# A change to a kernel

A Trainium2 kernel in raw Bass for eight cores. Each change is traced through the code before it is run; then its result is given, and at the end why.

## The inputs

From the reference program:

~~~python
kernel_name = 'mk_adj_seq_d4_adj_r2_3fea8d'
~~~

The reference program's inputs, by name, type and shape, before any split over the cores:

~~~text
x: float32 [8, 1024, 256]
adj: int32 [8, 1024, 1024]
L0_gnn_ln1_g: float32 [256]
L0_gnn_ln1_b: float32 [256]
L0_gnn_ln2_g: float32 [256]
L0_gnn_ln2_b: float32 [256]
L0_gnn_wq: float32 [256, 256]
L0_gnn_bq: float32 [256]
L0_gnn_wk: float32 [256, 256]
L0_gnn_bk: float32 [256]
L0_gnn_wv: float32 [256, 256]
L0_gnn_bv: float32 [256]
L0_gnn_wo: float32 [256, 256]
L0_gnn_bo: float32 [256]
L0_gnn_w1: float32 [256, 1024]
L0_gnn_b1: float32 [1024]
L0_gnn_w2: float32 [1024, 256]
L0_gnn_b2: float32 [256]
L1_gnn_W: float32 [512, 256]
L1_gnn_b: float32 [256]
L1_gnn_gamma: float32 [256]
L1_gnn_beta: float32 [256]
L2_gnn_Wq: float32 [256, 256]
L2_gnn_Wk: float32 [256, 256]
L2_gnn_Wv: float32 [256, 256]
L2_gnn_Wo: float32 [256, 256]
L2_gnn_bo: float32 [256]
L2_gnn_gamma: float32 [256]
L2_gnn_beta: float32 [256]
L3_gnn_Wq: float32 [2, 128, 256]
L3_gnn_bq: float32 [2, 128]
L3_gnn_Wk: float32 [2, 128, 256]
L3_gnn_bk: float32 [2, 128]
L3_gnn_Wc: float32 [2, 256, 256]
L3_gnn_ln_g: float32 [2, 256]
L3_gnn_ln_b: float32 [2, 256]
~~~

## The kernel

This version passes the check below. Parts that the changes do not touch are left out, as marked.

~~~python
import concourse.bass as bass
from concourse import mybir
from contextlib import ExitStack
F32 = mybir.dt.float32
F32R = mybir.dt.float32r
I32 = mybir.dt.int32
ALU = mybir.AluOpType
ACT = mybir.ActivationFunctionType
P = 128
D = 256
DC = D // P
BIG = 1.0e30
EPS = 1.0e-5
TURNED_BEFORE = 6
DV = D + 2
class Preload:
    def __init__(self, nc, ctx, N, w1, w2, w_fold, w_dir, gamma, beta, b1, b2):
        self.mask = ctx.enter_context(nc.sbuf_tensor("mask", [P, N // P, N], F32))
        flat = self.mask[:].rearrange("p t n -> p (t n)")
        self.places = [flat[:, i * DC * N:(i + 1) * DC * N] for i in range(4)]
        self.sources = (w1, w2, w_fold, w_dir)
        self.loaded = nc.alloc_semaphore(name="preloaded")
        self.rows = (gamma, beta, b1, b2)
        self.count = 16 * (3 + len(w_fold) + len(self.rows))
        self.col = ctx.enter_context(nc.sbuf_tensor("mlp_col", [P, 2, DC], F32))
        self.b1_col = ctx.enter_context(nc.sbuf_tensor("mlp_b1_col", [P, b1.shape[0] // P], F32))
        self.b2_row = ctx.enter_context(nc.sbuf_tensor("mlp_b2_row", [P, D], F32))
        self.w1, self.w2 = (place[:, 0:w.shape[0] // P * w.shape[1]].rearrange("p (c n) -> p c n", n=w.shape[1])
                            for place, w in zip(self.places, (w1, w2)))
        self.w_fold = [self.places[2][:, i * DC * D:(i + 1) * DC * D].rearrange("p (c n) -> p c n", n=D) for i in range(len(w_fold))]
        self.w_dir = self.places[3][:, 0:2 * DC * D].rearrange("p (j c n) -> p j c n", j=2, c=DC)
# ... lines 32 to 43 left out
class FirstNorm:
    def __init__(self, nc, ctx, x, z, tiles):
        def sb(name, shape):
            return ctx.enter_context(nc.sbuf_tensor(f"first_{name}", shape, F32))
        self.x, self.z, self.tiles = x, z, tiles
        self.stats, self.mean_var, self.c = sb("stats", [P, tiles, 6]), sb("mean_var", [P, tiles, 2]), sb("c", [P, 4, tiles])
        self.stats_part, self.stats_done, self.c_part, self.c_done, self.z_done = (
            nc.alloc_semaphore(name=f"first_{n}") for n in ("stats_part", "stats_done", "c_part", "c_done", "z_done"))
    def statistics(self, dve, t):
        dve.bn_stats(self.stats[:, t, :], self.x[:, t, :]).then_inc(self.stats_part, 1)
    def aggregate(self, dve):
        dve.wait_ge(self.stats_part, self.tiles)
        for t in range(self.tiles):
            dve.bn_aggr(self.mean_var[:, t, :], self.stats[:, t, :]).then_inc(self.stats_done, 1)
    def constants(self, pool, small):
        half, minus, eps = (small[:, k:k + 1].to_broadcast([P, self.tiles]) for k in range(3))
        pool.wait_ge(self.stats_done, self.tiles)
# ... lines 61 to 71 left out
class AttentionWeights:
    def __init__(self, nc, ctx, tag, wq, wk, wv, wo, bq, bk, bo, gamma, beta, score_scale, preload=None):
        def sb(name, shape, dt=F32):
            return ctx.enter_context(nc.sbuf_tensor(f"{tag}_{name}", shape, dt))
# ... lines 76 to 78 left out
        self.preload = preload
# ... lines 80 to 89 left out
        self.w_in, self.w_ps, self.w_part = (nc.alloc_semaphore(name=f"{tag}_{n}") for n in ("w_in", "w_ps", "w_part"))
# ... lines 91 to 93 left out
    def sync(self, sp):
        for raw, w in [] if self.preload else zip(self.raw, self.sources):
            sp.dma_start(raw[:], w.rearrange("(c p) n -> p c n", p=P)).then_inc(self.w_in, 16)
        sp.dma_start(self.gamma_row[:], self.gamma.partition_broadcast(P)).then_inc(self.w_in, 16)
        sp.dma_start(self.beta_row[:], self.beta.partition_broadcast(P)).then_inc(self.w_in, 16)
        if self.folded:
            sp.dma_start(self.bo_row[:], self.bo.partition_broadcast(P)).then_inc(self.w_in, 16)
        else:
            sp.dma_start(self.bqk[:, 0:1], self.bq.rearrange("(p o) -> p o", o=1)).then_inc(self.w_in, 16)
            sp.dma_start(self.bqk[:, 1:2], self.bk.rearrange("(p o) -> p o", o=1)).then_inc(self.w_in, 16)
    def fold(self, pe, j, m, banks):
# ... lines 105 to 109 left out
    def vector(self, dve, piece, banks=None):
        if piece == 0:
            dve.wait_ge(self.w_in, 16 * self.loads)
            if self.folded:
                for j in range(2):
                    dve.wait_ge(self.w_ps, j + 1)
                    dve.tensor_scalar(self.w_fold[j][:], banks[j][:].rearrange("p (c n) -> p c n", c=DC),
                                      self.score_scale if j == 0 else 1.0, None, ALU.mult).then_inc(self.w_part, 1)
            else:
                dve.tensor_scalar(self.raw[0][:], self.raw[0][:], self.score_scale, None, ALU.mult).then_inc(self.w_part, 1)
                dve.tensor_scalar(self.bqk[:, 0:1], self.bqk[:, 0:1], self.score_scale, None, ALU.mult).then_inc(self.w_part, 1)
        else:
            pairs = ([(self.w_fold[0], self.wq), (self.w_fold[1], self.wv)] if self.folded else
                     [(self.raw[0], self.wq), (self.raw[1], self.wk), (self.raw[2], self.wv)])
            full, (hi, lo) = pairs[piece - 1]
            dve.wait_ge(self.w_part, 2 * piece)
# ... lines 126 to 132 stand in the diff
    RING = 3
    QC = [DC if w.folded else 1 for w in weights]
    order = []
    for w, qc in zip(weights, QC):
# ... lines 137 to 143 stand in the diff
        return base[l] + max([i + 1 for i, f in enumerate(order[l]) if f[:len(kind)] == kind], default=0)
    def normed_by(g):
        return g // T * (T - 1) + min(g % T + 1, T - 1)
    with nc.cleanup_on_exit(), ExitStack() as ctx:
        def sb(name, shape, dt=F32):
            return ctx.enter_context(nc.sbuf_tensor(f"att_{name}", shape, dt))
        def pb(name, shape):
            return ctx.enter_context(nc.psum_tensor(f"att_{name}", shape, F32))
        def sem(name):
            return nc.alloc_semaphore(name=f"att_{name}")
# ... lines 154 to 157 left out
        kT = [(xT_hi, xT_lo) if w.folded else k_own for w in weights]
# ... lines 159 to 163 left out
        has_key = [sb(f"has_key{j}", [P, 1]) for j in range(2)]
        inv = sb("inv", [P, 2])
# ... lines 166 to 176 stand in the diff
        (proj_full, proj_hi, proj_lo, ones_made, score_full, bias_used, shifted, turned, exp_done, prob_high, prob_low_1,
         prob_low_2, out_full, out_read, has_key_made, inv_made, stats_part, stats_done, rstd_part, rstd_done, normed, new_part,
         new_done, res_biased, last_part, last_done) = (sem(n) for n in names.split())
        block = ctx.enter_context(nc.Block())
        xs = [x_in, x_other]
# ... lines 182 to 187 stand in the diff
            for t in range(T):
                if t < T - 1:
                    sp.wait_ge(new_done, normed_by(G - T + t))
                else:
                    sp.wait_ge(last_done, L)
                sp.dma_start(out_t[t], xs[L % 2][:, t, :]).then_inc(stored, 16)
            sp.wait_ge(stored, 16 * T)
        @block.gpsimd
        def _(pool):
# ... lines 197 to 216 left out
            def affine(g):
                l, t = divmod(g, T)
                w, new = weights[l], xs[(l + 1) % 2][:, t, :]
                pool.wait_ge(normed, normed_by(g))
# ... lines 221 to 226 stand in the diff
                    pool.tensor_tensor(xs[l % 2][:], xs[l % 2][:], w.bo_row[:].unsqueeze(1).to_broadcast([P, T, D]), ALU.add)\
                        .then_inc(res_biased, 1)
# ... lines 229 to 235 left out
        @block.scalar
        def _(act):
# ... lines 238 to 244 stand in the diff
                    dst, src = xT_hi[:, :, 2 * j * P:(2 * j + 2) * P], ps.rearrange("p (c n) -> p c n", c=DC)
                elif kind[0] == "Q":
                    dst, src, bias = qT_hi[:, kind[2], s], ps, 0.0 if w.folded else w.bqk[:, 0:1]
                elif kind[0] == "K":
                    dst, src, bias = kT[l][0][:, 0, s], ps, w.bqk[:, 1:2]
                else:
                    dst, src = v_hi[:, 2 * j:2 * j + 2, 0:D], ps.rearrange("p (t n) -> p t n", n=D)
                act.activation(dst, src, ACT.Identity, bias=bias).then_inc(proj_hi, 1)
            def exps(g):
                for h in range(2):
                    half = slice(h * T // 2, (h + 1) * T // 2)
                    act.wait_ge(turned, 2 * g + h + 1)
                    if g >= 2 and h == 0:
                        act.wait_ge(out_full, g - 1)
                    act.activation(prob[g % 2][:, half, :], ps_t[:, h * HALF:(h + 1) * HALF].rearrange("p (t n) -> p t n", n=P),
# ... lines 260 to 264 left out
            def normalise(g):
                l, t = divmod(g, T)
# ... lines 267 to 272 stand in the diff
                exps(l * T)
                end = (l + 1) * T
# ... lines 275 to 281 left out
        @block.tensor
        def _(pe):
            def three(out, l_hi, l_lo, r_hi, r_lo, n, last):
                pe.matmul(out, l_hi, r_hi, start=(n == 0), stop=False)
                pe.matmul(out, l_hi, r_lo, start=False, stop=False)
# ... lines 287 to 295 stand in the diff
                if kind[0] == "X":
                    if l > 0:
# ... lines 298 to 303 stand in the diff
                                              xs[l % 2][:, 2 * j + r, c * P:(c + 1) * P], ident[:])
# ... lines 305 to 310 stand in the diff
                            mm = three(ps[:, r * D:(r + 1) * D], xT_hi[:, c, ts], xT_lo[:, c, ts], w.wv[0][:, c, :],
                                       w.wv[1][:, c, :], c, DC - 1)
                else:
                    if not w.folded:
                        pe.wait_ge(w.w_part, w.steps)
                    if 4 * j + 2 >= TURNED_BEFORE or l > 0:
                        pe.wait_ge(proj_lo, place(l, ("X", 2 * j + 1)))
                    matrix = w.wq if kind[0] == "Q" else w.wk
# ... lines 319 to 322 left out
            def scores(g):
                l, t = divmod(g, T)
                if t == 0:
                    pe.wait_ge(proj_lo, max(place(l, kind) for kind in (("X",), ("K",), ("Q", 0))))
# ... lines 327 to 335 left out
            def turn(g):
                if g % T == 0:
                    pe.wait_ge(proj_lo, base[g // T + 1])
# ... lines 339 to 345 left out
            def weigh(g):
                if g == 0:
                    pe.wait_ge(ones_made, 3)
                else:
                    pe.wait_ge(out_read, g)
                for k in range(T):
                    if k == 0:
                        pe.wait_ge(prob_low_1, g + 1)
                    elif k == T // 2 or k == 3 * T // 4:
                        pe.wait_ge(prob_low_2, 2 * g + 4 * k // T - 1)
# ... lines 356 to 361 stand in the diff
                    fill(l, i)
                scores(first)
                fill(l, len(order[l]) - 1)
                scores(first + 1)
                turn(first)
                for g in range(first, end):
# ... lines 368 to 371 left out
                    if g >= end - EARLY and l + 1 < L:
                        fill(l + 1, g - end + EARLY)
# ... lines 374 to 379 stand in the diff
            inverses = 0
# ... lines 381 to 387 stand in the diff
                    s = slice(2 * j * P, (2 * j + 2) * P)
                    dst, src, hi = xT_lo[:, :, s], ps.rearrange("p (c n) -> p c n", c=DC), xT_hi[:, :, s]
                elif kind[0] == "Q":
                    dst, src, hi = qT_lo[:, kind[2], s], ps, qT_hi[:, kind[2], s]
                    bias = None if w.folded else w.bqk[:, 0:1]
                elif kind[0] == "K":
                    dst, src, hi, bias = kT[l][1][:, 0, s], ps, kT[l][0][:, 0, s], w.bqk[:, 1:2]
# ... lines 395 to 397 left out
                if bias is None:
                    dve.tensor_tensor(dst, src, hi.bitcast(F32), ALU.subtract).then_inc(proj_lo, 1)
                else:
                    dve.scalar_tensor_tensor(dst, src, bias, hi.bitcast(F32), ALU.add, ALU.subtract).then_inc(proj_lo, 1)
# ... lines 402 to 415 left out
            def finish(g):
                nonlocal inverses
                l, t = divmod(g, T)
                dve.wait_ge(out_full, g + 1)
                dve.reciprocal(inv[:, 0:1], ps_o[:, D:D + 1]).then_inc(inv_made, 1)
# ... lines 421 to 433 left out
                dve.scalar_tensor_tensor(y[g % 2][:], ps_o[:, 0:D], iv, xs[l % 2][:, t, :], ALU.mult, ALU.add).then_inc(out_read, 1)
            def statistics(g):
                dve.wait_ge(out_read, g + 1)
# ... lines 437 to 450 left out
            for l in range(L):
# ... lines 452 to 458 left out
                for g in range(first, end):
# ... lines 460 to 473 left out
                    if l == 0 and g < weights[1].pieces:
                        for w in weights[1:]:
# ... lines 476 to 478 left out
def make_mask(dve, mask, t):
    return dve.tensor_scalar(mask[:, t, :], mask[:, t, :].bitcast(I32), 0.0, -BIG, ALU.is_equal, ALU.mult)
# ... lines 481 to 486 stand in the diff
    NP = XB + YB
# ... lines 488 to 494 stand in the diff
            return ctx.enter_context(nc.psum_tensor(f"{tag}_{name}", shape, F32))
        def sem(name):
            return nc.alloc_semaphore(name=f"{tag}_{name}")
        w_hi, w_lo = w_parts
        bias_row, gamma_row, beta_row = sb("bias_row", [P, D]), sb("gamma_row", [P, D]), sb("beta_row", [P, D])
        ident, small = consts
# ... lines 501 to 510 left out
        ring = [pb(f"ring{i}", [P, HALF]) for i in range(RING)]
        ps_o = [pb(f"ps_o{i}", [P, 2, HALF]) for i in range(2)]
        names = ("rows_in kind_const_made ones_made proj_full proj_hi proj_lo kind1_made kind2_part kind2_made out_full out_read "
                 "fin_part stats_done rstd_part rstd_done normed new_part new_done mask_made")
        (rows_in, kind_const_made, ones_made, proj_full, proj_hi, proj_lo, kind1_made, kind2_part, kind2_made, out_full, out_read,
         fin_part, stats_done, rstd_part, rstd_done, normed, new_part, new_done, mask_made) = (sem(n) for n in names.split())
# ... lines 517 to 523 stand in the diff
                return ps.rearrange("p (j n) -> p j n", j=2), y_hi[:, n - XB, :, 0:D], y_lo[:, n - XB, :, 0:D]
            if n >= NP + NEXT:
                kind, j = PROJECTED_BEFORE[n - NP - NEXT][0], PROJECTED_BEFORE[n - NP - NEXT][-1]
                if kind == "Q":
                    return ps, nextQ[0][:, j, 0:HALF], nextQ[1][:, j, 0:HALF]
                return ps.rearrange("p (t n) -> p t n", n=D), nextV[0][:, 2 * j:2 * j + 2, 0:D], nextV[1][:, 2 * j:2 * j + 2, 0:D]
# ... lines 530 to 537 stand in the diff
                sp.dma_start(adj_sb[t % 2][:], adjT[0, t]).then_inc(adj_in[t % 2], 16)
            load_adj(0)
            load_adj(1)
            sp.dma_start(mask[:, EARLY_MASKS:T, :].bitcast(I32), adj_t[:, EARLY_MASKS:T, :]).then_inc(mask_in, 16)
            for t in range(T - 2):
# ... lines 543 to 550 stand in the diff
                pool.tensor_tensor(ln_c[:, 0:1], mean_var[:, 1:2], small[:, 2:3], ALU.add).then_inc(rstd_part, 1)
                pool.wait_ge(rstd_part, 3 * t + 1)
                pool.tensor_tensor(ln_c[:, 1:2], ln_c[:, 0:1], small[:, 0:1], ALU.pow).then_inc(rstd_part, 1)
                pool.wait_ge(rstd_part, 3 * t + 2)
                pool.tensor_tensor(ln_c[:, 3:4], mean_var[:, 0:1], ln_c[:, 1:2], ALU.mult).then_inc(rstd_part, 1)
                pool.wait_ge(rstd_part, 3 * t + 3)
                pool.tensor_tensor(ln_c[:, 2:3], ln_c[:, 3:4], small[:, 1:2], ALU.mult).then_inc(rstd_done, 1)
                if t < T - 1:
                    pool.wait_ge(normed, t + 1)
# ... lines 560 to 567 stand in the diff
                act.activation(hi, ps, ACT.Identity).then_inc(proj_hi, 1)
            def make_kind2(t):
                j = t % 2
# ... lines 571 to 573 left out
                if t >= 2:
                    act.wait_ge(out_full, t - 1)
# ... lines 576 to 586 left out
                normalise(t)
            for i in range(NEXT - 1):
                high(NP + i)
# ... lines 590 to 597 stand in the diff
                return pe.matmul(out, l_lo, r_hi, start=False, stop=(n == last))
            def turn(n, src, i):
                for c in range(DC):
                    for j in range(2):
                        mm = pe.transpose(ring[n % RING][:, (2 * c + j) * P:(2 * c + j + 1) * P],
                                          src[:, 2 * i + j, c * P:(c + 1) * P], ident[:])
                mm.then_inc(proj_full, 1)
            def turn_next(i):
                pe.wait_ge(proj_lo, NP + i - RING + 1)
                pe.wait_ge(new_done, 2 * i + 2)
                turn(NP + i, x_new, i)
            def project_next(n):
                kind, j = PROJECTED_BEFORE[n - NP - NEXT][0], PROJECTED_BEFORE[n - NP - NEXT][-1]
                pe.wait_ge(proj_lo, max(n - RING + 1, NP + 2))
# ... lines 612 to 623 left out
            def aggregate(t):
                j = t % 2
                pe.wait_ge(kind1_made, t + 1)
                if t >= 2:
                    pe.wait_ge(out_read, t - 1)
                for d, kind in ((0, kind1), (1, kind2)):
                    if d == 1:
                        pe.wait_ge(kind2_made, t + 1)
                    for k in range(T):
                        if t == 0 and d == 0:
                            pe.wait_ge(proj_lo, XB + k + 1)
                        pe.matmul(ps_o[j][:, d, 0:DV], kind[j][:, k, :], y_hi[:, k, d, :], start=(k == 0), stop=False)
                        mm = pe.matmul(ps_o[j][:, d, 0:DV], kind[j][:, k, :], y_lo[:, k, d, :], start=False, stop=(k == T - 1))
                mm.then_inc(out_full, 1)
            pe.wait_ge(ones_made, 3)
            for n in range(NP):
                if n >= RING:
                    pe.wait_ge(proj_lo, n - RING + 1)
                if n < XB:
                    turn(n, x_tok, n)
                else:
                    pe.wait_ge(proj_lo, (n - XB) // 2 + 1)
                    s = slice((n - XB) * P, (n - XB + 1) * P)
                    for c in range(DC):
                        mm = three(ring[n % RING][:].rearrange("p (j n) -> p j n", j=2), xT_hi[:, c, s], xT_lo[:, c, s],
# ... lines 649 to 652 left out
            for i in range(NEXT - 1):
                turn_next(i)
            aggregate(T - 1)
# ... lines 656 to 663 stand in the diff
            dve.memset(y_hi[:, :, :, D + 1:DV].bitcast(F32), 0.0).then_inc(ones_made, 1)
            dve.memset(y_lo[:, :, :, D:DV].bitcast(F32), 0.0).then_inc(ones_made, 1)
            def low(n):
                ps, hi, lo = parts_of(n)
                dve.wait_ge(proj_hi, n + 1)
                dve.tensor_tensor(lo, ps, hi.bitcast(F32), ALU.subtract).then_inc(proj_lo, 1)
            def make_kind1(t):
                j = t % 2
                dve.wait_ge(adj_in[j], 16 * (t // 2 + 1))
                if t >= 2:
                    dve.wait_ge(out_full, t - 1)
                dve.tensor_scalar(kind1[j][:], adj_sb[j][:], 1.0, None, ALU.is_equal).then_inc(kind1_made, 1)
            def finish(t):
                j = t % 2
                dve.wait_ge(out_full, t + 1)
                dve.tensor_scalar(cnt[:], ps_o[j][:, :, D:D + 1], TINY, None, ALU.add).then_inc(fin_part, 1)
# ... lines 680 to 682 left out
                dve.scalar_tensor_tensor(mean1[:], ps_o[j][:, 0, 0:D], inv[:, 0, :], bias_row[:], ALU.mult, ALU.add).then_inc(fin_part, 1)
                dve.wait_ge(fin_part, 5 * t + 3)
                dve.scalar_tensor_tensor(mean12[:], ps_o[j][:, 1, 0:D], inv[:, 1, :], mean1[:], ALU.mult, ALU.add).then_inc(fin_part, 1)
# ... lines 686 to 688 left out
                dve.scalar_tensor_tensor(y[:], mean12[:], 0.0, x_tok[:, t, :], ALU.max, ALU.add).then_inc(out_read, 1)
                dve.wait_ge(out_read, t + 1)
# ... lines 691 to 693 left out
            for n in range(NP):
# ... lines 695 to 697 left out
                if n in MASKS_AT:
                    dve.wait_ge(mask_in, 16)
                    make_mask(dve, mask, EARLY_MASKS + MASKS_AT.index(n)).then_inc(mask_made, 1)
            dve.wait_ge(rows_in, 16 * 3)
            for t in range(T):
                if t + 2 < T:
                    make_kind1(t + 2)
                if t == T - 1:
                    for i in range(NEXT - 1):
                        low(NP + i)
# ... lines 708 to 710 left out
            low(NP + NEXT - 1)
            dve.wait_ge(fin_part, 5 * T + 1)
            dve.wait_ge(rstd_part, 3 * T - 1)
# ... lines 714 to 719 stand in the diff
EARLY_TILES = 2
EDGE = 0.1
Q_PARTS, K_PARTS = (0, 0, 1), (0, 1, 0)
PARTS = len(Q_PARTS)
class HeadsBias:
    def __init__(self, nc, ctx, tag, adj, N):
        def sb(name, shape, dt=F32):
            return ctx.enter_context(nc.sbuf_tensor(f"{tag}_{name}", shape, dt))
        self.N = N
        self.adj_t = adj[0].rearrange("(t p) m -> t p m", p=P)
        self.edges = [sb(f"edges{j}", [P, N]) for j in range(2)]
        self.bias = [sb(f"bias{j}", [P, N]) for j in range(2)]
        self.adj_in = [nc.alloc_semaphore(name=f"{tag}_adj_in{j}") for j in range(2)]
        self.mask_made, self.edge_made, self.bias_made = (
            nc.alloc_semaphore(name=f"{tag}_{n}") for n in ("mask_made", "edge_made", "bias_made"))
# ... lines 735 to 753 left out
def heads_project(nc, tag, consts, x_in, x_tok, qT, kT, q_stack, k_stack, qk_in, v, bias, g1, b1, wq, bq, wk, bk, wv, bv, N):
    T = N // P
    HALF = 512
    RING = 7
    SCALE = -float(HD) ** -0.5
    HT = T // 2
# ... lines 760 to 763 left out
    with nc.cleanup_on_exit(), ExitStack() as ctx:
        def sb(name, shape, dt=F32):
            return ctx.enter_context(nc.sbuf_tensor(f"{tag}_{name}", shape, dt))
        def sem(name):
            return nc.alloc_semaphore(name=f"{tag}_{name}")
# ... lines 769 to 783 left out
        ring = [ctx.enter_context(nc.psum_tensor(f"{tag}_ring{i}", [P, HALF], F32)) for i in range(RING)]
# ... lines 785 to 792 left out
        block = ctx.enter_context(nc.Block())
# ... lines 794 to 798 left out
        def _(sp):
            for j in range(XQ):
                part = slice(j * T // XQ, (j + 1) * T // XQ)
                sp.dma_start(x_tok[:, part, :], x_t[:, part, :]).then_inc(x_loaded[j], 16)
                if j == XQ // 2 - 1:
                    sp.dma_start(w_raw[1][:], wk.rearrange("(c p) n -> p c n", p=P)).then_inc(w_in[1], 16)
            for i, w in ((0, wq), (2, wv)):
                sp.dma_start(w_raw[i][:], w.rearrange("(c p) n -> p c n", p=P)).then_inc(w_in[i], 16)
            sp.dma_start(bv_row[:], bv.partition_broadcast(P)).then_inc(bv_in, 16)
            for g in range(2):
                bias.load(sp, g)
            for c in range(DC):
                sp.wait_ge(low, AT["K", c, 1] + 1)
                stack_chunk(sp, k_stack, kT, K_PARTS, qk_in[c], c, slice(0, N))
                sp.wait_ge(low, max(AT["K", c, 1], AT["Q", c, 0]) + 1)
                stack_chunk(sp, q_stack, qT, Q_PARTS, qk_in[c], c, slice(0, EARLY_TILES * P))
        @block.gpsimd
        def _(pool):
            pool.memset(ident[:], 0.0).then_inc(ready, 1)
            for k, value in enumerate((-0.5, -1.0, EPS)):
                pool.memset(small[:, k:k + 1], value).then_inc(ready, 1)
            pool.wait_ge(ready, 4)
            pool.affine_select(out=ident[:], in_=ident[:], compare_op=ALU.not_equal, fill=1.0,
                               base=0, pattern=[[-1, P]], channel_multiplier=1).then_inc(ready, 1)
            for j in range(2):
                half = slice(j * HT, (j + 1) * HT)
                e = [small[:, k:k + 1].to_broadcast([P, HT]) for k in range(3)]
                pool.wait_ge(stats_done, (j + 1) * HT)
                pool.tensor_tensor(ln_c[:, 0, half], mean_var[:, half, 1], e[2], ALU.add).then_inc(rstd_part, 1)
                pool.wait_ge(rstd_part, 3 * j + 1)
                pool.tensor_tensor(ln_c[:, 1, half], ln_c[:, 0, half], e[0], ALU.pow).then_inc(rstd_part, 1)
                pool.wait_ge(rstd_part, 3 * j + 2)
                pool.tensor_tensor(ln_c[:, 3, half], mean_var[:, half, 0], ln_c[:, 1, half], ALU.mult).then_inc(rstd_part, 1)
                pool.wait_ge(rstd_part, 3 * j + 3)
                pool.tensor_tensor(ln_c[:, 2, half], ln_c[:, 3, half], e[1], ALU.mult).then_inc(rstd_done, 1)
            bias.make_bias(pool, 0)
        @block.scalar
        def _(act):
# ... lines 837 to 844 left out
            for n, tile in enumerate(SEQ):
                if tile == ("K", 0, 0):
                    normalise(1)
                if tile[0] == "V":
                    continue
                act.wait_ge(full, n + 1)
                if tile[0] == "X":
                    ts = slice(2 * tile[1] * P, (2 * tile[1] + 2) * P)
                    act.activation(zT_hi[:, :, ts], ring[n % RING][:].rearrange("p (c n) -> p c n", c=DC), ACT.Identity).then_inc(high, 1)
# ... lines 854 to 860 left out
                if tile == ("Q", 1, 0):
# ... lines 862 to 864 left out
        def _(pe):
# ... lines 866 to 891 left out
            for n, tile in enumerate(SEQ):
                kind = tile[0]
                ps = ring[n % RING]
                if n >= RING:
                    pe.wait_ge(low, n - RING + 1)
# ... lines 897 to 916 left out
                else:
# ... lines 918 to 923 left out
                    pe.wait_ge(low, AT["X", 2 * k + 1] + 1)
# ... lines 925 to 930 left out
                if tile == ("X", 3):
# ... lines 932 to 936 left out
        def _(dve):
            def statistics(j):
                tiles = range(j * HT, (j + 1) * HT)
# ... lines 940 to 978 left out
            for n, tile in enumerate(SEQ):
# ... lines 980 to 995 left out
                if tile == ("V", 0):
# ... lines 997 to 1000 left out
                if tile[0] == "V":
                    dve.wait_ge(full, n + 1)
                else:
                    dve.wait_ge(high, n + 1 - sum(done[0] == "V" for done in SEQ[:n]))
                if tile[0] == "X":
# ... lines 1006 to 1008 left out
                elif tile[0] == "V":
# ... lines 1010 to 1021 left out
                if tile == ("Q", 1, 0):
                    bias.make_mask(dve, 0)
class HeadsBuffers:
    def __init__(self, nc, ctx, tag, N):
        def sb(name, shape, dt=F32):
            return ctx.enter_context(nc.sbuf_tensor(f"{tag}_{name}", shape, dt))
        T, NG = N // P, H // GROUP
        self.wo = sb("wo_raw", [P, DC, D]), sb("wo_hi", [P, DC, D], F32R), sb("wo_lo", [P, DC, D], F32R)
        self.bo_row = sb("bo_row", [P, D])
        self.score = [sb(f"score{i}", [P, N]) for i in range(3)]
        self.row_min = [sb(f"row_min{i}", [P, 1]) for i in range(3)]
        self.prob = [sb(f"prob{i}", [P, N]) for i in range(2)]
        self.sums = [sb(f"sums{j}", [P, H]) for j in range(3)]
        self.probT = [sb(f"probT{m}", [P, GROUP, T, P]) for m in range(2)]
        self.outT = sb("outT", [P, NG, P])
        self.inv, self.att = sb("inv", [P, H, 1]), sb("att", [P, H, HD])
        self.attT = sb("attT_hi", [P, DC, P], F32R), sb("attT_lo", [P, DC, P], F32R)
def heads_and_mlp(nc, tag, consts, x_res, x_new, qT, kT, q_stack, k_stack, qk_in, v, bias, buffers, preload, first_norm, wo, bo,
                  fold, w_dir_parts, adj, N):
    T = N // P
    HALF = 512
    NG = H // GROUP
    STEPS = T * H
    LAST = STEPS - 1
    with nc.cleanup_on_exit(), ExitStack() as ctx:
        def sem(name):
            return nc.alloc_semaphore(name=f"{tag}_{name}")
# ... lines 1049 to 1051 left out
        with ExitStack() as banks:
            def pb(name, shape):
                return banks.enter_context(nc.psum_tensor(f"{tag}_{name}", shape, F32))
            ps_s = [pb(f"ps_s{j}", [P, N]) for j in range(2)]
            ps_t = [pb(f"ps_t{i}", [P, HALF]) for i in range(3)]
            ps_o = pb("ps_o", [P, 2, NG, P])
# ... lines 1058 to 1066 left out
        def bank(*use):
            return ps_t[slot_at[use] % len(ps_t)]
# ... lines 1069 to 1072 left out
        block = ctx.enter_context(nc.Block())
        @block.sync
        def _(sp):
            for c in range(DC):
                stack_chunk(sp, q_stack, qT, Q_PARTS, qk_in[DC], c, slice(EARLY_TILES * P, N))
            sp.dma_start(wo_raw[:], wo.rearrange("(c p) n -> p c n", p=P)).then_inc(w_in, 16)
            sp.dma_start(bo_row[:], bo.partition_broadcast(P)).then_inc(w_in, 16)
            for g in range(2, T):
                sp.wait_ge(taken, (g - 1) * H)
                bias.load(sp, g)
            for landed in qk_in:
                sp.wait_ge(landed, 16 * 2 * PARTS)
            preload.load(sp)
            sp.wait_ge(score_full, STEPS)
            mlp.sync(sp)
        @block.gpsimd
        def _(pool):
            bias.make_bias(pool, 1)
            pool.wait_ge(w_in, 16 * 2)
            pool.tensor_tensor(x_res[:], x_res[:], bo_row[:].unsqueeze(1).to_broadcast([P, T, D]), ALU.add).then_inc(res_ready, 1)
            bias.make_bias(pool, 2)
            pool.tensor_copy(wo_hi[:], wo_raw[:]).then_inc(w_part, 1)
            pool.wait_ge(w_part, 1)
            pool.tensor_tensor(wo_lo[:], wo_raw[:], wo_hi[:].bitcast(F32), ALU.subtract).then_inc(w_split, 1)
            for g in range(3, T):
                bias.make_bias(pool, g)
            first_norm.constants(pool, consts[1])
            mlp.gpsimd(pool)
        @block.scalar
        def _(act):
# ... lines 1103 to 1109 left out
            def evacuate(n):
                act.wait_ge(turned, 2 * n + 1)
                act.activation(probT[n // GROUP % 2][:, n % GROUP, 0:T // 2, :],
                               bank("turn", n, 0)[:].rearrange("p (t n) -> p t n", n=P), ACT.Copy).then_inc(evac_a, 1)
# ... lines 1114 to 1143 left out
        def _(pe):
# ... lines 1145 to 1160 left out
            def wait_free(*use):
# ... lines 1162 to 1164 left out
                last = slots[i - len(ps_t)]
                if last[0] == "turn":
                    pe.wait_ge((evac_a, evac_d)[last[2]], last[1] + 1)
                elif last[0] == "raw":
                    pe.wait_ge(att_done, last[1] + 1)
                elif last[0] == "att":
                    pe.wait_ge(attT_low, last[1] + 1)
                else:
                    pe.wait_ge(x_done, last[1] + 1)
# ... lines 1174 to 1234 left out
            pe.wait_ge(preload.loaded, preload.count)
# ... lines 1236 to 1241 left out
        def _(dve):
# ... lines 1243 to 1251 left out
            def evacuate(n):
                dve.wait_ge(turned, 2 * n + 2)
                dve.tensor_copy(probT[n // GROUP % 2][:, n % GROUP, T // 2:T, :],
                                bank("turn", n, 1)[:].rearrange("p (t n) -> p t n", n=P)).then_inc(evac_d, 1)
# ... lines 1256 to 1266 left out
            def add_residual(g):
                dve.wait_ge(wo_full, g + 1)
                dve.wait_ge(res_ready, 1)
                dve.tensor_tensor(x_new[:, g, :], bank("out", g)[:, 0:D], x_res[:, g, :], ALU.add).then_inc(x_done, 1)
# ... lines 1271 to 1303 left out
class FeedForward:
    def __init__(self, nc, ctx, tag, consts, x_tok, x_out, preload, following, w_dir_parts, first_norm, adj, N):
        def sb(name, shape, dt=F32):
            return ctx.enter_context(nc.sbuf_tensor(f"{tag}_{name}", shape, dt))
        def pb(name, shape):
            return ctx.enter_context(nc.psum_tensor(f"{tag}_{name}", shape, F32))
        def sem(name):
            return nc.alloc_semaphore(name=f"{tag}_{name}")
        self.HALF = HALF = 512
        self.CT = CT = HALF // P
        self.NC = N // HALF
        self.preload, self.following, self.w_dir_parts, self.first_norm = preload, following, w_dir_parts, first_norm
# ... lines 1316 to 1329 left out
        self.ps_o = [pb(f"ps_o{i}", [P, HALF]) for i in range(2)]
# ... lines 1331 to 1337 left out
        self.z_done, self.res_done, self.out_full, self.x_done, self.mask_made, self.table_loaded = (
            sem(n) for n in "z_done res_done out_full x_done mask_made table_loaded".split())
        self.mask_in = [sem(f"mask_in{i}") for i in range(EARLY_MASKS // 2)]
    def sync(self, sp):
        self.following.sync(sp)
        for i, (split, count) in enumerate(((self.w1_split, 2), (self.w2_split, 2), (self.following.w_ps, 2))):
            sp.wait_ge(split, count)
            sp.dma_start(self.preload.mask[:, 2 * i:2 * i + 2, :].bitcast(I32), self.adj_t[:, 2 * i:2 * i + 2, :]).then_inc(self.mask_in[i], 16)
    def gpsimd(self, pool):
        CT, ln_c, mean_var = self.CT, self.ln_c, self.mean_var
        half, minus, eps = (self.small[:, k:k + 1].to_broadcast([P, CT]) for k in range(3))
        def norm_consts(c):
            pool.wait_ge(self.stats_done, c * CT)
            pool.tensor_tensor(ln_c[:, 0, :], mean_var[:, :, 1], eps, ALU.add).then_inc(self.rstd_part, 1)
            pool.wait_ge(self.rstd_part, 3 * c - 2)
            pool.tensor_tensor(ln_c[:, 1, :], ln_c[:, 0, :], half, ALU.pow).then_inc(self.rstd_part, 1)
            pool.wait_ge(self.rstd_part, 3 * c - 1)
            pool.tensor_tensor(ln_c[:, 3, :], mean_var[:, :, 0], ln_c[:, 1, :], ALU.mult).then_inc(self.rstd_part, 1)
            pool.wait_ge(self.rstd_part, 3 * c)
            pool.tensor_tensor(ln_c[:, 2, :], ln_c[:, 3, :], minus, ALU.mult).then_inc(self.rstd_done, 1)
        def residual(c):
            if c > 0:
                pool.wait_ge(self.z_done, CT * c)
            pool.tensor_tensor(self.x_c[c], self.x_c[c], self.preload.b2_row[:].unsqueeze(1).to_broadcast([P, CT, D]), ALU.add)\
                .then_inc(self.res_done, 1)
        pool.wait_ge(self.h_low, 1)
        residual(0)
        for c in range(1, self.NC):
            norm_consts(c)
            residual(c)
    def w1_high_part(self, act, k):
        act.wait_ge(self.preload.loaded, self.preload.count)
        act.activation(self.w1[0][:, :, self.w1_half[k]], self.preload.w1[:, :, self.w1_half[k]], ACT.Identity).then_inc(self.w1_high, 1)
    def w2_high_part(self, act, k):
        part = self.w2_half[k]
        act.activation(self.w2[0][:, part, :], self.preload.w2[:, part, :], ACT.Identity).then_inc(self.w2_high, 1)
# ... lines 1374 to 1379 left out
    def scalar(self, act):
# ... lines 1381 to 1383 left out
        for c in range(self.NC):
            for f in range(FT):
# ... lines 1386 to 1389 left out
                act.activation(h[f % 2][:], self.ps_h[f % 2][:], ACT.Gelu, bias=self.preload.b1_col[:, f:f + 1]).then_inc(self.h_gelu, 1)
# ... lines 1391 to 1411 left out
    def tensor(self, pe):
        CT, ps_h, ps_o = self.CT, self.ps_h, self.ps_o
# ... lines 1414 to 1430 left out
        def output(c, t, f):
# ... lines 1432 to 1438 left out
            if f == FT - 1:
                mm.then_inc(self.out_full, 1)
# ... lines 1441 to 1471 left out
    def vector(self, dve):
        CT, NC, h, (h_hi, h_lo) = self.CT, self.NC, self.h, self.h_parts
        stats, mean_var, w_dir_parts, preload = self.stats, self.mean_var, self.w_dir_parts, self.preload
        self.w1_low_part(dve, 1)
        for c in range(NC):
            last = c == NC - 1
# ... lines 1478 to 1495 left out
            for t in range(CT):
# ... lines 1497 to 1499 left out
                dve.wait_ge(self.out_full, CT * c + t + 1)
                dve.tensor_tensor(self.x_new[c][:, t, :], self.ps_o[t % 2][:, 0:D], self.x_c[c][:, t, :], ALU.add).then_inc(self.x_done, 1)
# ... lines 1502 to 1507 left out
                if last and t == 0:
                    dve.tensor_copy(w_dir_parts[0][:], preload.w_dir).then_inc(self.w_part, 1)
                if last and t == 1:
                    dve.wait_ge(self.w_part, 1)
                    dve.tensor_tensor(w_dir_parts[1][:], preload.w_dir, w_dir_parts[0][:].bitcast(F32), ALU.subtract).then_inc(self.w_part, 1)
                if last and 2 * t < EARLY_MASKS:
                    dve.wait_ge(self.mask_in[t], 16)
                    for m in (2 * t, 2 * t + 1):
                        make_mask(dve, preload.mask, m).then_inc(self.mask_made, 1)
def graph_net(nc, x, adj, adj_turned, ln1_g, ln1_b, ln2_g, ln2_b, wq0, bq0, wk0, bk0, wv0, bv0, wo0, bo0, w1, b1, w2, b2,
              w_dir, b_dir, gamma1, beta1, wq2, wk2, wv2, wo2, bo2, gamma2, beta2, wq3, bq3, wk3, bk3, wc3, gamma3, beta3,
              out):
    B, N, _ = x.shape
    out_stored = nc.alloc_semaphore(name="out_stored")
    T = N // P
    L, _, F = wq3.shape
    with ExitStack() as tokens:
        x_a, x_b = (tokens.enter_context(nc.sbuf_tensor(f"x_{n}", [P, T, D], F32)) for n in "ab")
        consts = [tokens.enter_context(nc.sbuf_tensor(n, [P, w], F32)) for n, w in (("ident", P), ("small", 3))]
        preload = Preload(nc, tokens, N, w1, w2, (wq2, wk2, wv2, wo2), w_dir, ln2_g, ln2_b, b1, b2)
        with ExitStack() as heads:
            qT, kT = (preload.parts(i, N) for i in range(2))
# ... lines 1530 to 1533 left out
            bias = HeadsBias(nc, heads, "bias", adj, N)
            first_norm = FirstNorm(nc, heads, x_b, x_a, T // 2)
            heads_project(nc, "proj", consts, x, x_a, qT, kT, q_stack, k_stack, qk_in, v, bias, ln1_g, ln1_b, wq0, bq0, wk0, bk0, wv0, bv0, N)
            buffers = HeadsBuffers(nc, heads, "heads", N)
        fold = AttentionWeights(nc, tokens, "fold_w", wq2, wk2, wv2, wo2, None, None, bo2, gamma2, beta2, float(D) ** -0.5, preload)
        w_dir_parts = [tokens.enter_context(nc.sbuf_tensor(f"w_dir_{part}", [P, 2, DC, D], F32R)) for part in ("hi", "lo")]
        heads_and_mlp(nc, "heads", consts, x_a, x_b, qT, kT, q_stack, k_stack, qk_in, v, bias, buffers, preload, first_norm, wo0, bo0,
# ... lines 1541 to 1550 stand in the diff
            "L2_gnn_Wq", "L2_gnn_Wk", "L2_gnn_Wv", "L2_gnn_Wo", "L2_gnn_bo", "L2_gnn_gamma", "L2_gnn_beta",
            "L3_gnn_Wq", "L3_gnn_bq", "L3_gnn_Wk", "L3_gnn_bk", "L3_gnn_Wc", "L3_gnn_ln_g", "L3_gnn_ln_b"]
def build_program(nc, shapes):
    args = []
    for name, (shape, dtype) in shapes.items():
        args.append(nc.dram_tensor(name, list(shape), dtype, kind="ExternalInput").ap())
    args.append(nc.dram_tensor("out", list(shapes["x"][0]), F32, kind="ExternalOutput").ap())
    graph_net(nc, *args)
def kernel(**inputs):
# ... lines 1560 to 1562 left out
    x, adj = np.asarray(inputs["x"]), np.asarray(inputs["adj"])
    B, N, _ = adj.shape
    adj_turned = adj.reshape(B, N // 128, 128, N // 128, 128).transpose(0, 1, 4, 3, 2)
# ... lines 1566 to 1577 left out
~~~

## The check

Each version is built for the chip and then run in the instruction-level simulator with its race detector on. The run must end, and the outputs must be finite and agree with the reference within bounds. A version can fail by a data race, a semaphore race, a deadlock, NaN or inf, wrong values, a read of memory that it has not written, or a refusal by the build. The simulator fills memory that was never written with NaN and refuses most reads of bytes that still belong to an earlier tile. The race detector takes semaphore waits and drains, with what follows from them, as order. Queue order serves between TensorE's matmuls and transposes, except in the row-tile case below; on another engine it does not order a compute instruction's write after an earlier compute instruction's read, whatever the distance. It also counts as data races, when nothing orders them, two engines on one PSUM bank and 32-partition quadrant, reads included; two matmuls from different row tiles of one tiling mode into one bank and quadrant; and two Pool instructions in which different Q7 cores both read or both write the same 16 partitions, the cores being counted from each operand's start partition. A wait on an engine's compute instruction covers its earlier compute instructions. Most reads of SBUF or PSUM bytes last written under another tensor's name are refused, padding included.

## Change 1, to the kernel above

~~~diff
--- before.py
+++ after.py
@@ -126,7 +126,7 @@
             dve.tensor_copy(hi[:], full[:]).then_inc(self.w_part, 1)
             dve.wait_ge(self.w_part, 2 * piece + 1)
             dve.tensor_tensor(lo[:], full[:], hi[:].bitcast(F32), ALU.subtract).then_inc(self.w_part, 1)
-def attention_layers(nc, consts, x_in, x_other, out, stored, mask, xT, qT, v, weights, N):
+def attention_layers(nc, consts, direction, x_in, x_other, out, stored, mask, xT, qT, v, weights, N):
     T = N // P
     HALF = 512
     L = len(weights)
@@ -137,7 +137,7 @@
         q0, q1 = ([("Q", h, m) for m in range(qc)] for h in range(2))
         k0, k1 = ([("K", h, 0)] * (not w.folded) for h in range(2))
         order.append([("X", 0), ("X", 1), ("X", 2)] + q0 + k0 + [("V", 0), ("V", 1), ("X", 3), ("V", 2)] + k1 + q1 + [("V", 3)])
-    order[0] = [f for f in order[0] if f not in PROJECTED_BEFORE and f not in [("X", i) for i in range(TURNED_BEFORE // 2)]]
+    order[0] = [("V", 1), ("V", 2), ("X", 3), ("Q", 1, 0), ("Q", 1, 1), ("V", 3)]
     base = [sum(len(o) for o in order[:l]) for l in range(L + 1)]
     EARLY = 2
     def place(l, kind):
@@ -166,11 +166,14 @@
         y = [sb(f"y{j}", [P, D]) for j in range(2)]
         stats, mean_var = sb("stats", [P, 6]), [sb(f"mean_var{j}", [P, 2]) for j in range(2)]
         ln_c = [sb(f"ln_c{j}", [P, 4]) for j in range(2)]
-        ps_s = [pb(f"ps_s{j}", [P, N]) for j in range(2)]
+        ps_p = pb("ps_p", [P, HALF])
+        ps_o = pb("ps_o", [P, HALF])
+        ps_s = [pb("ps_s0", [P, N])]
         ps_t = pb("ps_t", [P, N])
-        ps_o = pb("ps_o", [P, HALF])
-        ps_p = pb("ps_p", [P, HALF])
+        ps_s.append(pb("ps_s1", [P, N]))
         ring = [ps_p[:], ps_t[:, 0:HALF], ps_t[:, HALF:2 * HALF]]
+        def bank(l, i):
+            return ring[(base[l] + i + (l == 0)) % RING]
         names = ("proj_full proj_hi proj_lo ones_made score_full bias_used shifted turned exp_done prob_high prob_low_1 "
                  "prob_low_2 out_full out_read has_key_made inv_made stats_part stats_done rstd_part rstd_done normed new_part "
                  "new_done res_biased last_part last_done")
@@ -182,6 +185,8 @@
         G = L * T
         @block.sync
         def _(sp):
+            direction.sync(sp)
+            sp.wait_ge(direction.new_done, T)
             for w in weights[1:]:
                 w.sync(sp)
             out_t = out[0].rearrange("(t p) d -> t p d", p=P)
@@ -221,6 +226,7 @@
                 pool.tensor_tensor(new, new, w.gamma_row[:], ALU.mult).then_inc(new_part, 1)
                 pool.wait_ge(new_part, normed_by(g))
                 pool.tensor_tensor(new, new, w.beta_row[:], ALU.add).then_inc(new_done, 1)
+            direction.gpsimd(pool)
             for l, w in enumerate(weights):
                 if w.folded:
                     pool.wait_ge(proj_full, place(l, ("X",)))
@@ -238,7 +244,7 @@
             def high(l, i):
                 kind, n, w = order[l][i], base[l] + i, weights[l]
                 act.wait_ge(proj_full, n + 1)
-                ps = ring[n % RING]
+                ps = bank(l, i)
                 j, bias = kind[1], 0.0
                 s = slice(j * HALF, (j + 1) * HALF)
                 if kind[0] == "X":
@@ -267,6 +273,7 @@
                 act.wait_ge(rstd_done, g + 1)
                 act.activation(xs[(l + 1) % 2][:, t, :], y[g % 2][:], ACT.Identity, bias=ln_c[g % 2][:, 2:3],
                                scale=ln_c[g % 2][:, 1:2]).then_inc(normed, 1)
+            direction.scalar(act)
             for l in range(L):
                 for i in range(EARLY if l else 0, len(order[l])):
                     high(l, i)
@@ -287,9 +294,11 @@
                 return pe.matmul(out, l_lo, r_hi, start=False, stop=(n == last))
             def fill(l, i):
                 kind, n, w, j = order[l][i], base[l] + i, weights[l], order[l][i][1]
-                ps = ring[n % RING]
+                ps = bank(l, i)
                 if n >= RING:
                     pe.wait_ge(proj_lo, n - RING + 1)
+                elif n == RING - 1:
+                    pe.wait_ge(direction.proj_lo, direction.tiles)
                 if l > 0 and 0 < i < RING:
                     pe.wait_ge(exp_done, 2 * l * T)
                 s = slice(j * HALF, (j + 1) * HALF)
@@ -298,6 +307,8 @@
                         pe.wait_ge(new_done, normed_by((l - 1) * T + 2 * j + 1))
                         if j == T // 2 - 1:
                             pe.wait_ge(last_done, l)
+                    else:
+                        pe.wait_ge(direction.new_done, T)
                     for c in range(DC):
                         for r in range(2):
                             mm = pe.transpose(ps[:, (2 * c + r) * P:(2 * c + r + 1) * P],
@@ -305,6 +316,8 @@
                 elif kind[0] == "V":
                     if 2 * j >= TURNED_BEFORE or l > 0:
                         pe.wait_ge(proj_lo, place(l, ("X", j)))
+                    elif i == 1:
+                        pe.wait_ge(direction.proj_lo, direction.tiles - len(PROJECTED_BEFORE))
                     for r in range(2):
                         ts = slice((2 * j + r) * P, (2 * j + r + 1) * P)
                         for c in range(DC):
@@ -356,6 +369,8 @@
                     mm = three(ps_o[:, 0:DV], prob_hi[g % 2][:, k, :], prob_lo[g % 2][:, k, :], v_hi[:, k, :], v_lo[:, k, :],
                                k, T - 1)
                 mm.then_inc(out_full, 1)
+            direction.tensor(pe)
+            pe.wait_ge(direction.out_read, T - 1)
             for l in range(L):
                 first, end = l * T, (l + 1) * T
                 for i in range(EARLY if l else 0, len(order[l]) - 1):
@@ -374,6 +389,7 @@
                     weigh(g)
         @block.vector
         def _(dve):
+            direction.vector(dve)
             dve.memset(v_hi[:, :, D:D + 1].bitcast(F32), 1.0).then_inc(ones_made, 1)
             dve.memset(v_hi[:, :, D + 1:DV].bitcast(F32), 0.0).then_inc(ones_made, 1)
             dve.memset(v_lo[:, :, D:DV].bitcast(F32), 0.0).then_inc(ones_made, 1)
@@ -381,7 +397,7 @@
             def low(l, i):
                 kind, n, w = order[l][i], base[l] + i, weights[l]
                 dve.wait_ge(proj_hi, n + 1)
-                ps = ring[n % RING]
+                ps = bank(l, i)
                 j, bias = kind[1], None
                 s = slice(j * HALF, (j + 1) * HALF)
                 if kind[0] == "X":
@@ -481,6 +497,10 @@
 KINDS_AT = (7, 9)
 MASKS_AT = (8, 10)
 PROJECTED_BEFORE = [("Q", 0, 0), ("Q", 0, 1), ("V", 0)]
+class Direction:
+    def __init__(self, sync, gpsimd, scalar, tensor, vector, out_full, out_read, proj_lo, new_done, tiles):
+        self.sync, self.gpsimd, self.scalar, self.tensor, self.vector = sync, gpsimd, scalar, tensor, vector
+        self.out_full, self.out_read, self.proj_lo, self.new_done, self.tiles = out_full, out_read, proj_lo, new_done, tiles
 def direction_layer(nc, tag, consts, nextT, nextQ, nextV, following, x_tok, x_new, adj, mask, adjT, w_parts, bias, gamma, beta, N):
     T = N // P
     XB, YB = T // 2, T
@@ -488,7 +508,7 @@
     RING = 4
     HALF = 512
     NEXT = TURNED_BEFORE // 2
-    with nc.cleanup_on_exit(), ExitStack() as ctx:
+    with ExitStack() as ctx:
         def sb(name, shape, dt=F32):
             return ctx.enter_context(nc.sbuf_tensor(f"{tag}_{name}", shape, dt))
         def pb(name, shape):
@@ -517,7 +537,6 @@
         adj_in = [sem(f"adj_in{j}") for j in range(2)]
         mask_in = sem("mask_in")
         adj_t = adj[0].rearrange("(t p) m -> p t m", p=P)
-        block = ctx.enter_context(nc.Block())
         def parts_of(n):
             ps = ring[n % RING][:]
             if XB <= n < NP:
@@ -530,8 +549,7 @@
             (hi, lo), i = ((xT_hi, xT_lo), n) if n < XB else (nextT, n - NP)
             s = slice(2 * i * P, (2 * i + 2) * P)
             return ps.rearrange("p (c n) -> p c n", c=DC), hi[:, :, s], lo[:, :, s]
-        @block.sync
-        def _(sp):
+        def sync(sp):
             for dst, src in ((bias_row, bias), (gamma_row, gamma), (beta_row, beta)):
                 sp.dma_start(dst[:], src.partition_broadcast(P)).then_inc(rows_in, 16)
             def load_adj(t):
@@ -543,8 +561,7 @@
                 sp.wait_ge(kind1_made, t + 1)
                 sp.wait_ge(kind2_made, t + 1)
                 load_adj(t + 2)
-        @block.gpsimd
-        def _(pool):
+        def gpsimd(pool):
             pool.wait_ge(rows_in, 16 * 3)
             for t in range(T):
                 pool.wait_ge(stats_done, t + 1)
@@ -560,8 +577,7 @@
                     pool.tensor_tensor(x_new[:, t, :], x_new[:, t, :], gamma_row[:], ALU.mult).then_inc(new_part, 1)
                     pool.wait_ge(new_part, t + 1)
                     pool.tensor_tensor(x_new[:, t, :], x_new[:, t, :], beta_row[:], ALU.add).then_inc(new_done, 1)
-        @block.scalar
-        def _(act):
+        def scalar(act):
             def high(n):
                 ps, hi, _ = parts_of(n)
                 act.wait_ge(proj_full, n + 1)
@@ -590,8 +606,7 @@
             normalise(T - 2)
             for n in range(NP + NEXT - 1, NP + NEXT + len(PROJECTED_BEFORE)):
                 high(n)
-        @block.tensor
-        def _(pe):
+        def tensor(pe):
             def three(out, l_hi, l_lo, r_hi, r_lo, n, last):
                 pe.matmul(out, l_hi, r_hi, start=(n == 0), stop=False)
                 pe.matmul(out, l_hi, r_lo, start=False, stop=False)
@@ -656,8 +671,7 @@
             turn_next(NEXT - 1)
             for n in range(NP + NEXT, NP + NEXT + len(PROJECTED_BEFORE)):
                 project_next(n)
-        @block.vector
-        def _(dve):
+        def vector(dve):
             dve.memset(kind_const[:, 0:1], -2.0).then_inc(kind_const_made, 1)
             dve.memset(kind_const[:, 1:2], 1.0).then_inc(kind_const_made, 1)
             dve.memset(y_hi[:, :, :, D:D + 1].bitcast(F32), 1.0).then_inc(ones_made, 1)
@@ -714,6 +728,7 @@
             dve.scalar_tensor_tensor(x_new[:, T - 1, :], y[:], ln_c[:, 1:2], beta_row[:], ALU.mult, ALU.add).then_inc(new_done, 1)
             for n in range(NP + NEXT, NP + NEXT + len(PROJECTED_BEFORE)):
                 low(n)
+        return Direction(sync, gpsimd, scalar, tensor, vector, out_full, out_read, proj_lo, new_done, NP + NEXT + len(PROJECTED_BEFORE))
 H = 8
 HD = D // H
 GROUP = P // HD
@@ -1541,10 +1556,10 @@
                       fold, w_dir_parts, adj, N)
         xT, qT = ([tokens.enter_context(nc.sbuf_tensor(f"{n}T_{part}", [P, DC, N], F32R)) for part in ("hi", "lo")] for n in "xq")
         v = [tokens.enter_context(nc.sbuf_tensor(f"v_{part}", [P, T, DV], F32R)) for part in ("hi", "lo")]
-        direction_layer(nc, "dir", consts, xT, qT, v, fold, x_a, x_b, adj, preload.mask, adj_turned, w_dir_parts, b_dir, gamma1, beta1, N)
+        direction = direction_layer(nc, "dir", consts, xT, qT, v, fold, x_a, x_b, adj, preload.mask, adj_turned, w_dir_parts, b_dir, gamma1, beta1, N)
         last = [AttentionWeights(nc, tokens, f"att{k}_w", wq3[k], wk3[k], wc3[k], None, bq3[k], bk3[k], None, gamma3[k],
                                  beta3[k], float(F) ** -0.5) for k in range(L)]
-        attention_layers(nc, consts, x_b, x_a, out, out_stored, preload.mask, xT, qT, v, [fold] + last, N)
+        attention_layers(nc, consts, direction, x_b, x_a, out, out_stored, preload.mask, xT, qT, v, [fold] + last, N)
 _WEIGHTS = ["L0_gnn_ln1_g", "L0_gnn_ln1_b", "L0_gnn_ln2_g", "L0_gnn_ln2_b",
             "L0_gnn_wq", "L0_gnn_bq", "L0_gnn_wk", "L0_gnn_bk", "L0_gnn_wv", "L0_gnn_bv", "L0_gnn_wo", "L0_gnn_bo",
             "L0_gnn_w1", "L0_gnn_b1", "L0_gnn_w2", "L0_gnn_b2", "L1_gnn_W", "L1_gnn_b", "L1_gnn_gamma", "L1_gnn_beta",
~~~

### Trace

**Step 1. The diff, hunk by hunk.**
- `attention_layers` takes `direction`; `order[0]` becomes `V1, V2, X3, Q10, Q11, V3`.
- PSUM is allocated as `ps_p, ps_o, ps_s0, ps_t, ps_s1`; `bank(l, i)` shifts the ring by one for layer 0. `high`, `fill` and `low` use it.
- sync: `direction.sync`, then a wait on `direction.new_done` at T, before the weight loads.
- gpsimd, scalar and vector run the direction body first. tensor does too, then waits `direction.out_read` at T-1.
- `fill`: new waits at n == 2, at X of layer 0, and at V with i == 1.
- `direction_layer` loses `cleanup_on_exit` and its Block. Its bodies become functions returned in `Direction`; its tensors are released at return, before the bodies are emitted.
- `graph_net` passes the object on.

**Step 2. Sizes and banks.** X0..X3 cover two tiles each, so T=8 and N=1024. Direction: `ring` takes four banks and `ps_o` two pairs, so in allocation order ring is 0-3, ps_o0 is 4-5, ps_o1 is 6-7. Released and taken again in order, attention has ps_p=0, ps_o=1, ps_s0=2-3, ps_t=4-5, ps_s1=6-7. Both fill the eight banks of 2 KiB. The layers now share one Block, so each first use needs a semaphore.

**Step 3. Ring indices.** `ring[(base[l] + i + (l == 0)) % RING]`. Layer 0: i=0→1 (bank 4), 1→2 (bank 5), 2→0 (bank 0), 3→1, 4→2, 5→0. Within the layer the distance stays 3, so `pe.wait_ge(proj_lo, n - RING + 1)` names the previous user: n=3 waits 1, n=5 waits 3.

At the seam, base[1]=6, and layer 1's i=0 also gives index 0, the bank that n=5 used. Its own wait asks only for 4. Can n=6 overwrite n=5 before `low` reads it? `fill(l + 1, ...)` comes at g=6, after `turn(first)`, which holds PE with `pe.wait_ge(proj_lo, base[g // T + 1])` = 6. So n=5 has been read. An unfolded layer has 12 entries, so later bases (18, 30) keep index i%3, and i=1,2 hit ps_t under the `exp_done` wait as intended.

**Step 4. Direction's last ring tiles.** NP=12, NEXT=3: turns are n=12, 13, 14 in banks 0, 1, 2; projections n=15, 16, 17 in banks 3, 0, 1. `tiles` = 12+3+3 = 18, which is the number of `low` increments on its `proj_lo`.

**Step 5. fill(0,0) = V1 into bank 4.** The last user of banks 4-5 is aggregate(6), read by finish(6) on DVE. `pe.wait_ge(direction.out_read, T - 1)` = 7 is that finish's increment, and it covers DVE's earlier PSUM reads. finish(7) reads banks 6-7 only, so no engines share a bank there.

The operand xT tiles 2-3 comes from n=13. PE has passed `pe.wait_ge(proj_lo, max(n - RING + 1, NP + 2))` = 14 in `project_next`, so n=13's low part is complete, and its high part before it. `wv` already served V0.

**Step 6. fill(0,1) = V2 into bank 5.** It needs tiles 4-5 from n=14. `2 * j` = 4 is below 6, so the `elif i == 1` arm runs: 18-3 = 15, exactly n=14 done. Bank 5 falls under step 5's wait.

**Step 7. fill(0,2) = X3 into bank 0.** `elif n == RING - 1` holds for n=2 and waits 18, so banks 0-3 have been read by both ScalarE and DVE. Then `pe.wait_ge(direction.new_done, T)` covers tiles 6-7 of x_b: Pool gives seven increments, DVE the eighth. Eight is every increment, so no partial mixture of the two engines can meet it.

**Step 8. Remaining fills and first scores.** Q(1,·): `4 * j + 2` = 6 takes the wait on `place(0, ("X", 3))` = 3, X3 being at i=2. V3 waits 3 as well. scores(0) writes banks 2-3 after the 18 wait. scores(1) writes 6-7 after new_done 8; DVE issues that last increment after finish(7)'s reads, and the wait covers them. Is Q0 present, given that `place(0, ("Q", 0))` is 0? Its two projections are among the 18. weigh(0) writes bank 1, whose last user was n=17, also among the 18.

**Step 9. SBUF reuse.** Attention buffers and the later weights lie over released direction tensors. DMA: `sp.wait_ge(direction.new_done, T)` precedes `w.sync`. Who might still read direction bytes at that point? Pool's gamma_row and beta_row reads come before its own increments; DVE's y, ln_c and beta_row reads end with the eighth. PE's kind and y_hi reads precede out_full, which finish waits on. ScalarE's reads end in normed or kind2_made, both upstream.

The direction work after that touches only nextQ, nextV and PSUM. ScalarE's `prob`, and DVE's results on scores, follow PE instructions behind X3. That order also reaches DVE's own earlier reads, so queue order is not relied on. `high` and `low` in layer 0 write xT, qT and v, which were allocated before direction and stay live.

**Step 10. v and x.** The memsets write v columns D and up; direction's V0 writes 0:D, so they are disjoint. They stay ahead of `pe.wait_ge(ones_made, 3)`. Pool's in-place `bo_row` add on x_b waits `proj_full` at place X = 3, which is X3 after new_done 8: every transpose of x_b has finished, and so has DVE's write of tile 7. Layer 0 writes x_a only after scores, past direction's reads of x_tok. The mask written by DVE in direction is covered by DVE's later `dve.wait_ge(out_read, t + 1)`.

**Step 11. Deadlock.** No direction body waits on an attention semaphore. ScalarE ends with high(14..17), DVE with low(15..17), Pool with t=7. PE's new waits need 7, 15, 18 and 8, all supplied by those bodies. SP holds back weights that layer 0's fills do not use, and layer 1's pieces are split after the `w_in` wait.

**Step 12. Handles and closures.** The bodies use tensors whose ExitStack has closed. In the printed passing code `buffers` and `bias` are likewise used after `with ExitStack() as heads` ends, so the builder accepts such handles. Direction's semaphores lie outside attention's cleanup, as `out_stored` and `preload.loaded` lie outside every one. Some DVE and Pool helpers are left out; whether one of them touches an attention buffer early is not shown.

**Step 13. Weighing.** No printed access lacks an order. The riskiest new one is PE writing banks 4-5 while DVE may still be finishing direction; `pe.wait_ge(direction.out_read, T - 1)` closes it. Next is the repeated bank 0 across layers, closed by turn's wait on base[1]. What remains is a helper among the left-out lines. The forecast is that the version will pass.

Verdict before the run: it passes the check (chance of passing: 82 in 100).

### Result

The version passed the check. It also gave the right result on a Trainium2 chip.

## Why change 1 passed

A near version failed with a data race:

~~~text
RaceCondition: Single-core race (core 0)
WRITE(att0_w_w_raw0) without proper synchronization with prior op READ(dir_bias_row) which is DVE instruction #436, but this WRITE is only synchronized with DVE instructions through #431. The current op is SDMA packets on HWDGE queue of SP (qSPDynamicHW) engines 0,1,2,3,4,5,6,7,8,9,10,11,12,13,14,15 (#65 on engine 0).
[cut]
~~~

From that version to this one:

~~~diff
--- before.py
+++ after.py
@@ -187,5 +187,5 @@
         def _(sp):
             direction.sync(sp)
-            sp.wait_ge(direction.out_full, T)
+            sp.wait_ge(direction.new_done, T)
             for w in weights[1:]:
                 w.sync(sp)
~~~

The DMA into `att0_w_w_raw0` is where the near version broke. `direction_layer` now returns its functions, and its `ExitStack` closes on that return, so its tensors are released before the bodies are emitted. `AttentionWeights` then takes the same bytes, while the direction bodies still run in the same Block. Before this change the two layers were separate Blocks. The order now rests on `sp.wait_ge(direction.new_done, T)`, which stands before `w.sync(sp)`.

The near version waited for `direction.out_full` at T instead. The last aggregate on TensorE raises that count, and it is the very count `finish(t)` on VectorE begins with: `dve.wait_ge(out_full, t + 1)`. After it VectorE still reads the bias in the instruction on `ps_o[j][:, 0, 0:D]` and `bias_row[:]`. The message names that pair: WRITE `att0_w_w_raw0` against READ `dir_bias_row`, DVE instruction #436, ordered only through #431.

The eighth `new_done` is VectorE's write of `x_new[:, T - 1, :]`, which comes after `finish(T - 1)` in its queue. By the check's rule, a wait on a compute instruction covers that engine's earlier compute instructions, so the bias read is included. Pool's seven increments precede it in the count. The rule comes from the check; the reuse comes from the code and the message.

The trace in hindsight. Every printed number recounts correctly. Step 9 decided it: it asked who still reads direction bytes when the DMA starts, and closed on `new_done`. It lists "y, ln_c and beta_row reads" and does not name `bias_row`, the tensor in the near version's message, though the same wait covers it. Step 12 leaned on left-out helpers and on accepting handles after release; the pass settles the handles, and shows no early access by a helper in that run. The bank hand-overs in steps 4 to 8 are sound as printed. Step 9 is too narrow in one sentence: the direction work left after the eighth `new_done` does not touch "only nextQ, nextV and PSUM", since nothing printed makes that increment wait for `project_next` on TensorE, whose projections also read the turned tokens in xT and the folded weights. Neither was allocated in direction's `ExitStack`; Pool's last two instructions on `ln_c`, which was, can also come after that increment, and this run reported no race on them.

To carry over. When two layers are merged into one Block and the later layer's tensors reuse the earlier one's bytes, check that the wait before each DMA covers each engine's last read or write of the bytes it overwrites: for example, that it comes from that instruction, from a later compute instruction or a drain of its engine, or from an instruction that stands behind a wait on one of these, not just from the producer that a reader itself waits for.
